# A change to a kernel

A Trainium2 kernel in raw Bass. Each change is traced through the code before it is run; then its result is given, and at the end why.

## The inputs

From the reference program:

~~~python
kernel_name = 'mk_dlrm_tower_d1_rec_r8_cf98f0'
~~~

The reference program's inputs, by name, type and shape:

~~~text
dense_ctx: float32 [1024, 16]
ids: int32 [1024, 39]
tbl_0: float32 [1250, 32]
tbl_1: float32 [12500, 32]
tbl_2: float32 [1000, 32]
tbl_3: float32 [1250, 32]
tbl_4: float32 [1000, 32]
tbl_5: float32 [1000, 32]
tbl_6: float32 [125000, 32]
tbl_7: float32 [1000, 32]
tbl_8: float32 [1250, 32]
tbl_9: float32 [1000, 32]
tbl_10: float32 [1000, 32]
tbl_11: float32 [1000, 32]
tbl_12: float32 [1250, 32]
tbl_13: float32 [12500, 32]
tbl_14: float32 [1250, 32]
tbl_15: float32 [125000, 32]
tbl_16: float32 [1250, 32]
tbl_17: float32 [12500, 32]
tbl_18: float32 [1250, 32]
tbl_19: float32 [1250, 32]
tbl_20: float32 [125000, 32]
tbl_21: float32 [12500, 32]
tbl_22: float32 [1000, 32]
tbl_23: float32 [125000, 32]
tbl_24: float32 [125000, 32]
tbl_25: float32 [1000, 32]
tbl_26: float32 [1000, 32]
tbl_27: float32 [1000, 32]
tbl_28: float32 [1000, 32]
tbl_29: float32 [1000, 32]
tbl_30: float32 [1000, 32]
tbl_31: float32 [1250, 32]
tbl_32: float32 [1000, 32]
tbl_33: float32 [125000, 32]
tbl_34: float32 [125000, 32]
tbl_35: float32 [12500, 32]
tbl_36: float32 [1000, 32]
tbl_37: float32 [12500, 32]
tbl_38: float32 [1000, 32]
W_top1: float32 [208, 512]
b_top1: float32 [512]
W_top2: float32 [512, 256]
b_top2: float32 [256]
W_top3: float32 [256, 1]
L0_rec_W1: float32 [1521, 128]
L0_rec_W2: float32 [2496, 128]
~~~

## The kernel

This version passes the check below. Parts that the changes do not touch are left out, as marked.

~~~python
from contextlib import ExitStack
import concourse.bass as bass
import numpy as np
from concourse import mybir
B = 1024
NF = 39
D = 32
K1 = 128
HALF = K1 // 2
HH = HALF // 2
K2 = 128
DC = 16
T1, T2 = 512, 256
P = 128
TILES = B // P
QUARTERS = 4
GT = 512
GB = GT // D
ACC = 256
QUAD = P // D
COPIES = P // NF
KX = COPIES * NF
HM = (NF + 1) // 2
IN_HALF = (HM, NF - HM)
GI = NF
GR = HALF + GI
GQ = 32
STEPS = P // QUAD
STEP = STEPS // QUARTERS
BLOCKS = [(0, 12, 0, 0, 0), (12, 24, 0, GQ, 0), (24, 36, 0, 2 * GQ, 0), (36, NF, 0, 3 * GQ, 0),
          (GQ, NF, GQ, 3 * GQ, NF - 36)]
GSLOTS = 12
NARR = 5
NPROD = 7
FIRST = 4
TURN_BEHIND = 2
ALU = mybir.AluOpType
ACT = mybir.ActivationFunctionType
AXIS = mybir.AxisListType
F32 = mybir.dt.float32
I32 = mybir.dt.int32
ARRAYS_OF = [(0, 1), (1, 2), (0, 2), (1, 3), (0, 3), (2, 3), (0, 4)]
LAST_USE = [max(k for k, of in enumerate(ARRAYS_OF) if a in of) for a in range(NARR)]
BASE_SETS = [(0, 1, 3, 10), (0, 4, 15, 20), (0, 6, 14, 27)]
LEFT_STEP = 17
HEAD = 2
EACH = 8
TURN_AT = (6, 11, 13)
WARM_UP = 6
GOES = 3
PART = NF // GOES
RING = 5
CUT = 2
def lookup_pairs(table_rows):
    fits = [f for f, rows in enumerate(table_rows) if rows % EACH == 0 and rows // EACH <= P]
    out = []
    for c in range(GOES):
        own = [f for f in fits if f // PART == c]
        out += [(own[i], own[i + 1]) for i in range(0, len(own) - 1, 2)]
    return out
def pieces():
    out = [(a, c * NF, base[a], NF) for a in range(1, 4) for c, base in enumerate(BASE_SETS)]
    return out + [(4, 0, LEFT_STEP, NF), (4, NF, 0, NF)]
def plan_products():
    fields = [[r % NF for r in range(KX)]] + [[None] * KX for _ in range(1, NARR)]
    for a, row, field, rows in pieces():
        fields[a][row:row + rows] = [(field + r) % NF for r in range(rows)]
    pair = [[(i, j) for i, j in zip(fields[a], fields[b]) if j is not None] for a, b in ARRAYS_OF]
    assert len({(min(p), max(p)) for rows in pair for p in rows}) == sum(map(len, pair)) == NF * (NF + 1) // 2
    return pair
ROWS_OF = [len(rows) for rows in plan_products()]
def constants():
    part = {"ident": np.eye(P, dtype=np.float32)}
    part["near"] = -(np.arange(P, dtype=np.float32)[:, None] + (EACH - 1) / (2 * EACH))
    part["row"] = np.tile(np.arange(EACH, dtype=np.float32), (P, 1))
    return part
def columns_of(part):
    at, out = 0, {}
    for name, a in part.items():
        out[name] = (at, at + a.shape[1])
        at += a.shape[1]
    return out, at
def build(nc, ap, out):
    cols, ncols = columns_of(constants())
    table_rows = [ap[f"tbl_{f}"].shape[0] for f in range(NF)]
    pairs = lookup_pairs(table_rows)
    lookups = [f for pair in pairs for f in pair]
    npairs = len(pairs)
    jobs = [(t, i) for t in range(HEAD) for i in range(npairs)]
    head_cuts = (0, 2, 5, npairs, npairs + (npairs + 1) // 2, len(jobs))
    table_cuts = list(range(0, npairs, 2)) + [npairs]
    with ExitStack() as ctx:
        def sb(name, shape, dt=F32):
            return ctx.enter_context(nc.sbuf_tensor(name, shape, dt))
        def bank(name):
            return ctx.enter_context(nc.psum_tensor(name, [P, 512], F32))
        def sem(name):
            return ctx.enter_context(nc.semaphore(name))
# ... lines 99 to 102 left out
        w_top1_z2 = sb("w_top1_z2", [P, T1])
        w_top1_z1 = sb("w_top1_z1", [HALF + DC, T1])
        w_top2 = sb("w_top2", [P, T1 // P, T2])
        w_top3 = sb("w_top3", [P, T2 // P])
        b_top1 = sb("b_top1", [P, T1 // P])
        b_top2 = sb("b_top2", [P, T2 // P])
        ids = sb("ids", [P, TILES, NF], I32)
        x = sb("x", [P, RING, PART, D])
        tok = sb("tok", [P, 2, STEPS, HALF + KX])
        x_apart = sb("x_apart", [P, 2, STEP, QUAD * GI])
        xt = sb("xt", [KX, 2, 2 * GT])
        arrays = sb("arrays", [KX, 2, NARR - 1, 2 * GT])
        prod = sb("prod", [P, 2, NPROD, 2 * GT])
        m_sum = sb("m_sum", [P, HM, P])
        g_sum = sb("g_sum", [P, GSLOTS, P])
        z2 = sb("z2", [P, P])
        z1_odd = sb("z1_odd", [HALF, P])
        small = sb("small", [P, 2, P])
        z1_dense = small[0:HALF + DC, :, :]
        y = small[3 * D:3 * D + 1, :, :]
        h1 = sb("h1", [P, T1 // P, P])
        h2 = sb("h2", [P, T2 // P, P])
        def rooms(of):
            taken = [0]
            def room(columns):
                taken[0] += columns
                assert taken[0] <= of.shape[-1]
                return of[:, taken[0] - columns:taken[0]]
            return room
        early = rooms(prod[:, 0, :, :].rearrange("p k n -> p (k n)"))
        late = rooms(prod[:, 1, :, :].rearrange("p k n -> p (k n)"))
        sums = rooms(m_sum[:, 0:HM - 1, :].rearrange("p m n -> p (m n)"))
        tables = late(len(lookups) * EACH * D).rearrange("p (f n) -> p f n", n=EACH * D)
        head_ids = [early(npairs * 2 * P), late(npairs * 2 * P)]
        one_hot = [sums(2 * P) for _ in range(2)]
        picked = [sums(2 * EACH * D) for _ in range(2)]
        row_of = late(HEAD * NF).bitcast(I32)
        row_mask = late(HEAD * NF * EACH).rearrange("p (t f c) -> p t f c", t=HEAD, c=EACH)
        w_pair_turned = early(NPROD * HALF).rearrange("p (k n) -> p k n", n=HALF)
        w_final1_turned = early(GSLOTS * HALF).rearrange("p (k n) -> p k n", n=HALF)
        def ids_of(lo, hi):
            t = lo // npairs
            return head_ids[t][:, (lo - t * npairs) * 2 * P:(hi - t * npairs) * 2 * P]
        acc = bank("acc")
        fresh = [bank("fresh0"), bank("fresh1")]
        misc = bank("misc")
        gram = ctx.enter_context(nc.psum_tensor("gram", [P, 4, 512], F32))
        last_z1 = gram[:, 0, :]
        last_h1 = [fresh[0][:, 0:P], fresh[1][:, 0:P], acc[:, 0:P], gram[:, 1, 0:P]]
        last_h2 = [misc[:, 0:P], gram[:, 2, 0:P]]
        def cf(name):
            return const[:, cols[name][0]:cols[name][1]]
        s_ids = sem("s_ids")
        s_head_ids = [sem(f"s_head_ids{i}") for i in range(len(head_cuts) - 1)]
        s_const = sem("s_const")
        s_table = [sem(f"s_table{i}") for i in range(len(table_cuts) - 1)]
        s_wpair = sem("s_wpair")
        s_wfinal1 = sem("s_wfinal1")
# ... lines 161 to 163 left out
        head_gathered = [sem(f"head_gathered{c}") for c in range(HEAD * GOES)]
        gathered = [sem(f"gathered{s}") for s in range(RING)]
# ... lines 166 to 169 left out
        rows_found = sem("rows_found")
        masks_ready = sem("masks_ready")
        one_hot_ready = sem("one_hot_ready")
        lookup_done = sem("lookup_done")
        picked_ready = sem("picked_ready")
        looked_up = sem("looked_up")
        fields_turned = sem("fields_turned")
        fields_copied = sem("fields_copied")
        apart_ready = sem("apart_ready")
        xtr_done = sem("xtr_done")
        xt_ready = sem("xt_ready")
        array_ready = [None] + [[sem(f"array_ready{a}_{s}") for s in range(2)] for a in range(1, NARR)]
        prod_ready = [sem(f"prod_ready{k}") for k in range(NPROD)]
        main_done = sem("main_done")
        hidden_turned = sem("hidden_turned")
        gram_done = [sem("gram_done_a"), sem("gram_done_b")]
        sums_kept = sem("sums_kept")
        last_kept = sem("last_kept")
# ... lines 188 to 201 left out
        y_ready = sem("y_ready")
        y_out = [sem("y_out0"), sem("y_out1")]
        block = ctx.enter_context(nc.Block())
        end = QUARTERS * TILES
        def jobs_up_to(t, c):
            return len([i for tile, i in jobs if tile < t or (tile == t and pairs[i][0] // PART <= c)])
        @block.sync
        def _(sp):
            sp.dma_start(ids[:, :, :], ap["ids"].rearrange("(t p) f -> p t f", p=P)).then_inc(s_ids, 16)
            def load_head_ids(i):
                lo, hi = head_cuts[i:i + 2]
                sp.dma_start(ids_of(lo, hi).bitcast(I32), ap["head_ids"][lo * 2 * P:hi * 2 * P].partition_broadcast(P))\
                  .then_inc(s_head_ids[i], 16)
            def load_tables(i):
                lo, hi = table_cuts[i:i + 2]
                sp.dma_start(tables[:, 2 * lo:2 * hi, :], ap["head_tables"][:, 2 * lo:2 * hi, :]).then_inc(s_table[i], 16)
            sp.dma_start(const[:, :], ap["const"]).then_inc(s_const, 16)
            for i in range(len(table_cuts) - 1):
                load_head_ids(i)
                load_tables(i)
            for i in range(len(table_cuts) - 1, len(head_cuts) - 1):
                load_head_ids(i)
            sp.dma_start(w_pair[:, :, :], ap["w_pair"]).then_inc(s_wpair, 16)
            sp.dma_start(w_pair_turned, ap["w_pair_turned"]).then_inc(s_wpair, 16)
            sp.dma_start(w_final1[:, :, :], ap["w_final1"]).then_inc(s_wfinal1, 16)
            sp.dma_start(w_final1_turned, ap["w_final1_turned"]).then_inc(s_wfinal1, 16)
            sp.dma_start(w_layer2[:, :, :], ap["w_layer2"]).then_inc(s_wlayer2, 16)
            sp.dma_start(w_top1_z1[0:HALF, :], ap["W_top1"][0:HALF, :]).then_inc(s_wtop, 16)
            sp.dma_start(w_top1_z2[:, :], ap["W_top1"][HALF:HALF + K2, :]).then_inc(s_wtop, 16)
            sp.dma_start(w_top1_z1[HALF:, :], ap["W_top1"][HALF + K2:, :]).then_inc(s_wtop, 16)
            sp.dma_start(w_top2[:, :, :], ap["W_top2"].rearrange("(k p) n -> p k n", p=P)).then_inc(s_wtop, 16)
            sp.dma_start(w_top3[:, :], ap["W_top3"]).then_inc(s_wtop, 16)
            sp.dma_start(b_top1[:, :], ap["b_top1"]).then_inc(s_wtop, 16)
            sp.dma_start(b_top2[:, :], ap["b_top2"]).then_inc(s_wtop, 16)
            def build_arrays(quarter):
                sp.wait_ge(xt_ready, 2 * (quarter + 1))
                for a, row, field, rows in pieces()[::2 if quarter < 2 else 1]:
                    if quarter >= 2:
                        sp.wait_ge(prod_ready[LAST_USE[a]], 2 * (quarter - 1))
                    sp.dma_start(arrays[row:row + rows, quarter % 2, a - 1, :], xt[field:field + rows, quarter % 2, :])\
                      .then_inc(array_ready[a][quarter % 2], 16)
            for quarter in range(end):
                build_arrays(quarter)
            sp.wait_ge(y_out[0], 16 * TILES // 2)
            sp.wait_ge(y_out[1], 16 * TILES // 2)
        @block.gpsimd
        def _(pool):
            pool.wait_ge(s_ids, 16)
            for t in range(TILES):
                for c in range(GOES):
                    part = GOES * t + c
                    if part >= RING:
                        pool.wait_ge(fields_turned, part - RING + 1)
                    for i in range(PART):
                        f = c * PART + i
                        if t < HEAD and f in lookups:
                            continue
                        pool.indirect_dma_start(
                            out=x[:, part % RING, i, :], out_offset=None, in_=ap[f"tbl_{f}"],
                            in_offset=bass.IndirectOffsetOnAxis(ap=ids[:, t, f:f + 1], axis=0),
                        ).then_inc(head_gathered[part] if t < HEAD else gathered[part % RING], 16)
        @block.tensor
        def _(pe):
            def look_up(at):
# ... lines 266 to 269 left out
                for k in range(2):
                    rows = table_rows[pairs[i][k]] // EACH
                    if at >= 2 and k == 0:
                        pe.wait_ge(picked_ready, at - 1)
                    last = nc.tensor.matmul(gram[:, at % 2, k * EACH * D:(k + 1) * EACH * D],
                                            one_hot[at % 2][0:rows, k * P:(k + 1) * P], tables[0:rows, 2 * i + k, :],
                                            start=True, stop=True)
                last.then_inc(lookup_done, 1)
            def transposes(quarter):
                t, q = divmod(quarter, QUARTERS)
                pe.wait_ge(fields_copied, 2 * (t + 1))
                for g in range(2):
                    if quarter >= 1:
                        pe.wait_ge(xt_ready, 2 * (quarter - 1) + g + 1)
                    for u in range(QUAD):
                        last = nc.tensor.transpose(fresh[g][0:KX, u * P:(u + 1) * P],
                                                   tok[:, t % 2, q * STEP + g * QUAD + u, HALF:], cf("ident"))
                    last.then_inc(xtr_done, 1)
            def hidden(quarter, k):
                if k == 0 and quarter >= 1:
                    pe.wait_ge(hidden_turned, quarter)
                rows = ROWS_OF[k]
                pe.wait_ge(prod_ready[k], 2 * quarter + 2)
                by_s = prod[0:rows, quarter % 2, k, :].rearrange("p (r s d) -> p s r d", s=QUAD, d=D)
                for half in range(2):
# ... lines 295 to 300 left out
            def gram_sums(quarter, g):
                t, q = divmod(quarter, QUARTERS)
                pe.wait_ge(hidden_turned, quarter + 1)
                pe.wait_ge(apart_ready, quarter + 1)
                if quarter == 0:
                    pe.wait_ge(picked_ready, len(jobs))
                else:
                    pe.wait_ge(sums_kept, quarter)
                for u in range(QUAD):
                    last = nc.tensor.matmul(gram[0:GR, 2 * g + u // 2, (u % 2) * QUAD * GI:(u % 2 + 1) * QUAD * GI],
                                            tok[:, t % 2, q * STEP + g * QUAD + u, 0:GR],
                                            x_apart[:, quarter % 2, g * QUAD + u, :], start=True, stop=True)
                last.then_inc(gram_done[g], 1)
            def layer2_z2(t):
                pe.wait_ge(sums_kept, QUARTERS * (t + 1) + (1 if t == TILES - 1 else 0))
                if t == 0:
                    pe.wait_ge(s_wlayer2, 16)
                for m in range(HM):
                    last = nc.tensor.matmul(misc[:, 0:P], w_layer2[:, m, :], m_sum[:, m, :],
                                            start=(m == 0), stop=(m == HM - 1))
                if t == TILES - 1:
                    last.then_inc(last_z2_done, 1)
            def layer2_z1(t, to=misc):
                if t == 0:
                    pe.wait_ge(final1_ready, 1)
                for m in range(GSLOTS):
                    c = m % 2
                    last = nc.tensor.matmul(to[c * HALF:(c + 1) * HALF, P:2 * P], w_final1[:, m, :],
                                            g_sum[:, m, :], start=(m < 2), stop=(m >= GSLOTS - 2))
                last.then_inc(z_done, 1)
# ... lines 331 to 342 left out
            def tower2(t):
                pe.wait_ge(h1_ready, t + 1)
                for c in range(T2 // P):
                    for k in range(T1 // P):
                        last = nc.tensor.matmul(misc[:, c * P:(c + 1) * P], w_top2[:, k, c * P:(c + 1) * P], h1[:, k, :],
                                                start=(k == 0), stop=(k == T1 // P - 1))
                last.then_inc(h2_done, 1)
            def tower3(t):
                pe.wait_ge(h2_ready, t + 1)
                for k in range(T2 // P):
                    last = nc.tensor.matmul(misc[0:1, 0:P], w_top3[:, k:k + 1], h2[:, k, :],
                                            start=(k == 0), stop=(k == T2 // P - 1))
                last.then_inc(y_done, 1)
# ... lines 356 to 365 left out
            for quarter in range(end):
# ... lines 367 to 376 left out
                if t >= 1 and q == 1:
                    layer2_z2(t - 1)
                    layer2_z1(t - 1)
                if t >= 1 and q == 2:
                    tower1(t - 1)
                if t >= 1 and q == 3:
                    tower2(t - 1)
                if 1 <= quarter < end - 1:
                    gram_sums(quarter - 1, 0)
                    gram_sums(quarter - 1, 1)
            def keep_warm(n):
                for _ in range(n):
                    nc.tensor.matmul(fresh[1][:, 0:P], cf("ident"), cf("ident"), start=True, stop=True)
            def last_tower1():
                pe.wait_ge(xt_ready, 2 * end)
                pe.wait_ge(z2_ready, TILES)
                pe.wait_ge(s_dense[(TILES - 1) % 2], 16 * (TILES // 2))
                for c in range(T1 // P):
                    nc.tensor.matmul(last_h1[c], w_top1_z2[:, c * P:(c + 1) * P], z2[:, :],
                                     start=True, stop=False)
                pe.wait_ge(z1_ready, TILES)
                for c in range(T1 // P):
                    nc.tensor.matmul(last_h1[c], w_top1_z1[:, c * P:(c + 1) * P],
                                     z1_dense[:, (TILES - 1) % 2, :], start=False, stop=True).then_inc(last_h1_done, 1)
            def last_tower2():
                for k in range(T1 // P):
                    pe.wait_ge(last_h1_ready[k % 2], k // 2 + 1)
                    for c in range(T2 // P):
                        last = nc.tensor.matmul(last_h2[c], w_top2[:, k, c * P:(c + 1) * P], h1[:, k, :],
                                                start=(k == 0), stop=(k == T1 // P - 1))
                last.then_inc(last_h2_done, 1)
            pe.wait_ge(xt_ready, 2 * end)
            keep_warm(3)
            tower3(TILES - 2)
# ... lines 411 to 424 left out
        def _(act):
            copy = ACT.Copy
            act.wait_ge(s_const, 16)
            def find_near(i):
                at = ids_of(*head_cuts[i:i + 2])
                act.wait_ge(s_head_ids[i], 16)
                nc.scalar.activation(at, at.bitcast(I32), ACT.Abs, bias=cf("near"), scale=1 / EACH).then_inc(near_ready, 1)
            def copy_fields(t, c0, c1):
                act.wait_ge(fields_turned, GOES * t + c1)
                lo, n = HALF + c0 * PART, (c1 - c0) * PART
                for k in range(1, COPIES):
                    last = nc.scalar.activation(tok[:, t % 2, :, lo + k * NF:lo + k * NF + n], tok[:, t % 2, :, lo:lo + n],
                                                copy)
                last.then_inc(fields_copied, 1)
            def set_apart(quarter):
                t, q = divmod(quarter, QUARTERS)
                act.wait_ge(fields_turned, GOES * (t + 1))
                if quarter == 0:
                    act.wait_ge(zeroed, 3)
                if quarter >= 2:
                    act.wait_ge(gram_done[1], quarter - 1)
                for s in range(QUAD):
                    last = nc.scalar.activation(
                        x_apart[s * D:(s + 1) * D, quarter % 2, :, s * GI:(s + 1) * GI],
                        tok[s * D:(s + 1) * D, t % 2, q * STEP:(q + 1) * STEP, HALF:GR], copy)
                last.then_inc(apart_ready, 1)
            def keep_transposes(quarter):
                for g in range(2):
                    act.wait_ge(xtr_done, 2 * quarter + g + 1)
                    if quarter >= 2:
                        act.wait_ge(prod_ready[LAST_USE[0]], 2 * (quarter - 1))
                    nc.scalar.activation(xt[:, quarter % 2, g * GT:(g + 1) * GT], fresh[g][0:KX, :], copy)\
                      .then_inc(xt_ready, 1)
            def keep_sums(quarter):
                act.wait_ge(gram_done[0], quarter + 1)
                act.wait_ge(gram_done[1], quarter + 1)
                if quarter == 0:
                    act.wait_ge(zeroed, 2)
                    act.wait_ge(looked_up, len(jobs))
                if quarter % QUARTERS == 0 and quarter >= QUARTERS:
                    act.wait_ge(z_done, quarter // QUARTERS)
                src = gram[:, :, 0:2 * QUAD * GI].rearrange("p h (b i) -> p i h b", i=GI)
                at = (quarter % QUARTERS) * 2 * GB
                for half, fields in enumerate(IN_HALF):
                    to = m_sum[half * HALF:(half + 1) * HALF, 0:fields, at:at + 2 * GB]
                    nc.scalar.activation(to.rearrange("p m (h b) -> p m h b", h=4),
                                         src[0:HALF, half * HM:half * HM + fields, :, :], copy)
                for lo, hi, row, part, slot in BLOCKS:
                    rows = min(GQ, NF - row)
                    to = g_sum[part:part + rows, slot:slot + hi - lo, at:at + 2 * GB]
                    last = nc.scalar.activation(to.rearrange("p m (h b) -> p m h b", h=4),
                                                src[HALF + row:HALF + row + rows, lo:hi, :, :], copy)
                last.then_inc(sums_kept, 1)
            def keep_last_m_sums(g):
                act.wait_ge(gram_done[g], end)
                src = gram[:, 2 * g:2 * g + 2, 0:2 * QUAD * GI].rearrange("p h (b i) -> p i h b", i=GI)
                at = (QUARTERS - 1) * 2 * GB + g * GB
                for half, fields in enumerate(IN_HALF):
                    to = m_sum[half * HALF:(half + 1) * HALF, 0:fields, at:at + GB]
                    last = nc.scalar.activation(to.rearrange("p m (h b) -> p m h b", h=2),
                                                src[0:HALF, half * HM:half * HM + fields, :, :], copy)
                last.then_inc(sums_kept, 1)
            def keep_z(t):
                act.wait_ge(z_done, t + 1)
                nc.scalar.activation(z1_odd[:, :], misc[HALF:P, P:2 * P], copy)
                nc.scalar.activation(z2[:, :], misc[:, 0:P], copy).then_inc(z2_ready, 1)
            def relu1(t):
                if t == 0:
                    act.wait_ge(s_wtop, 7 * 16)
                act.wait_ge(h1_done, t + 1)
                for c in range(T1 // P):
                    last = nc.scalar.activation(h1[:, c, :], misc[:, c * P:(c + 1) * P], ACT.Relu,
                                                bias=b_top1[:, c:c + 1])
                last.then_inc(h1_ready, 1)
            def relu2(t):
                act.wait_ge(h2_done, t + 1)
                for c in range(T2 // P):
                    last = nc.scalar.activation(h2[:, c, :], misc[:, c * P:(c + 1) * P], ACT.Relu,
                                                bias=b_top2[:, c:c + 1])
                last.then_inc(h2_ready, 1)
            def keep_y(t):
                act.wait_ge(y_done, t + 1)
                if t >= 2:
                    act.wait_ge(y_out[t % 2], 16 * (t // 2))
                nc.scalar.activation(y[0:1, t % 2, :].rearrange("p (s r) -> p r s", s=QUAD),
                                     misc[0:1, 0:P].rearrange("p (r s) -> p r s", s=QUAD), copy).then_inc(y_ready, 1)
            def load_dense(t):
                if t >= 2:
                    act.wait_ge(h1_done, t - 1)
                act.dma_start(z1_dense[HALF:, t % 2, :], ap["dense_t"][:, t * P:(t + 1) * P]).then_inc(s_dense[t % 2], 16)
            def store_y(t):
                act.wait_ge(y_ready, t + 1)
                act.dma_start(out[:, t * P:(t + 1) * P], y[0:1, t % 2, :]).then_inc(y_out[t % 2], 16)
            for i in range(len(head_cuts) - 1):
                find_near(i)
            copy_fields(0, 0, CUT)
            copy_fields(0, CUT, GOES)
            def build_half(quarter):
                act.wait_ge(xt_ready, 2 * (quarter + 1))
                for a, row, field, rows in pieces()[1::2]:
                    act.dma_start(arrays[row:row + rows, quarter % 2, a - 1, :], xt[field:field + rows, quarter % 2, :])\
                       .then_inc(array_ready[a][quarter % 2], 16)
            for quarter in range(2):
                keep_transposes(quarter)
                build_half(quarter)
            for quarter in range(end):
                t, q = divmod(quarter, QUARTERS)
                if q == 0:
                    load_dense(t)
                if quarter >= 2:
                    keep_sums(quarter - 2)
                if t + 1 < TILES and q == 2:
                    copy_fields(t + 1, CUT, GOES)
                set_apart(quarter)
                if t + 1 < TILES and q == 1:
                    copy_fields(t + 1, 0, CUT)
                if quarter + 2 < end:
                    keep_transposes(quarter + 2)
                if t >= 2 and q == 0:
                    keep_y(t - 2)
                    store_y(t - 2)
                if t >= 1 and q == 1:
                    keep_z(t - 1)
                if t >= 1 and q == 2:
# ... lines 549 to 558 left out
            nc.scalar.activation(z2[:, :], misc[:, 0:P], copy).then_inc(z2_ready, 1)
            act.wait_ge(z_done, TILES)
            nc.scalar.activation(z1_odd[:, :], last_z1[HALF:P, P:2 * P], copy).then_inc(last_z1_odd, 1)
            for c in range(0, T1 // P, 2):
# ... lines 563 to 565 left out
            act.wait_ge(last_h2_done, 1)
            nc.scalar.activation(h2[:, 0, :], last_h2[0], ACT.Relu, bias=b_top2[:, 0:1]).then_inc(last_h2_ready, 1)
            keep_y(TILES - 1)
            store_y(TILES - 1)
        @block.vector
        def _(dve):
            nc.vector.memset(m_sum[:, HM - 1, :], 0.0).then_inc(zeroed, 1)
            nc.vector.memset(g_sum[:, :, :], 0.0).then_inc(zeroed, 1)
            def find_rows():
                nc.vector.tensor_single_scalar(row_of, ids[:, 0:HEAD, :].rearrange("p t f -> p (t f)"), EACH - 1,
                                               ALU.bitwise_and).then_inc(rows_found, 1)
                dve.wait_ge(rows_found, 1)
                of = row_of.rearrange("p (t f c) -> p t f c", t=HEAD, c=1).to_broadcast([P, HEAD, NF, EACH])
                row = cf("row").rearrange("p (t f c) -> p t f c", t=1, f=1).to_broadcast([P, HEAD, NF, EACH])
                nc.vector.tensor_tensor(row_mask, of, row, ALU.is_equal).then_inc(masks_ready, 1)
            def match_ids(at):
                dve.wait_ge(near_ready, len([c for c in head_cuts if at >= c]))
                if at >= 2:
                    dve.wait_ge(lookup_done, at - 1)
                nc.vector.tensor_single_scalar(one_hot[at % 2], ids_of(at, at + 1), 0.5, ALU.is_lt)\
                  .then_inc(one_hot_ready, 1)
            def pick(at):
                t, i = jobs[at]
                f0, f1 = pairs[i]
                dve.wait_ge(lookup_done, at + 1)
                if at >= 2:
                    dve.wait_ge(looked_up, at - 1)
                mask = row_mask[:, t, f0:f1 + 1:f1 - f0, :].rearrange("p l (c d) -> p l c d", d=1)\
                                                           .to_broadcast([P, 2, EACH, D])
                nc.vector.tensor_tensor(picked[at % 2].rearrange("p (l c d) -> p l c d", l=2, c=EACH),
                                        gram[:, at % 2, :].rearrange("p (l c d) -> p l c d", l=2, c=EACH), mask, ALU.mult)\
                  .then_inc(picked_ready, 1)
            def keep_picked(at):
                t, i = jobs[at]
                f0, f1 = pairs[i]
                part = GOES * t + f0 // PART
                dve.wait_ge(picked_ready, at + 1)
                if part >= RING:
                    dve.wait_ge(fields_turned, part - RING + 1)
                i0, i1 = f0 % PART, f1 % PART
                nc.vector.tensor_reduce(x[:, part % RING, i0:i1 + 1:i1 - i0, :],
                                        picked[at % 2].rearrange("p (l c d) -> p l d c", l=2, c=EACH),
                                        AXIS.X, ALU.add).then_inc(looked_up, 1)
            def look_up(at):
                pick(at)
                if at + 2 < len(jobs):
                    match_ids(at + 2)
                keep_picked(at)
            def turn_fields(t, c):
                part = GOES * t + c
                if t < HEAD:
                    dve.wait_ge(head_gathered[part], 16 * len([i for i in range(PART) if c * PART + i not in lookups]))
                    dve.wait_ge(looked_up, jobs_up_to(t, c))
                else:
                    first = HEAD * GOES + (part - HEAD * GOES) % RING
                    dve.wait_ge(gathered[part % RING], 16 * PART * ((part - first) // RING + 1))
                if t >= 2:
                    dve.wait_ge(gram_done[1], QUARTERS * (t - 1))
                to = tok[:, t % 2, :, HALF + c * PART:HALF + (c + 1) * PART]
                nc.vector.transpose(to.rearrange("p r f -> p f r"), x[:, part % RING, :, :]).then_inc(fields_turned, 1)
            def turn_hidden(quarter):
                t, q = divmod(quarter, QUARTERS)
                dve.wait_ge(main_done, quarter + 1)
                for half in range(2):
                    last = nc.vector.transpose(tok[:, t % 2, q * STEP:(q + 1) * STEP, half * HH:(half + 1) * HH],
                                               acc[:, half * ACC:(half + 1) * ACC]
                                               .rearrange("p (r d) -> p r d", d=D))
                last.then_inc(hidden_turned, 1)
            def multiply(quarter, k):
                if k == 0:
                    dve.wait_ge(xt_ready, 2 * (quarter + 1))
                    if quarter == 1:
                        dve.wait_ge(looked_up, len(jobs))
                    if quarter >= 2:
                        dve.wait_ge(main_done, quarter - 1)
                else:
                    dve.wait_ge(prod_ready[k - 1], 2 * quarter + 2)
                rows = ROWS_OF[k]
                operands = []
                for of in ARRAYS_OF[k]:
                    if of:
                        loads = 16 * len([p for p in pieces() if p[0] == of])
                        dve.wait_ge(array_ready[of][quarter % 2], loads * (quarter // 2 + 1))
                        operands.append(arrays[0:rows, quarter % 2, of - 1, :])
                    else:
                        operands.append(xt[0:rows, quarter % 2, :])
                for g in range(2):
                    lo, hi = g * GT, (g + 1) * GT
                    nc.vector.tensor_tensor(prod[0:rows, quarter % 2, k, lo:hi], operands[0][:, lo:hi],
                                            operands[1][:, lo:hi], ALU.mult).then_inc(prod_ready[k], 1)
            def add_z1(t, of=misc):
                dve.wait_ge(z2_ready, t + 1)
                if t >= 2:
                    dve.wait_ge(h1_done, t - 1)
                nc.vector.tensor_tensor(z1_dense[0:HALF, t % 2, :], of[0:HALF, P:2 * P], z1_odd[:, :], ALU.add)\
                  .then_inc(z1_ready, 1)
            dve.wait_ge(s_const, 16)
            dve.wait_ge(s_ids, 16)
            find_rows()
            dve.wait_ge(masks_ready, 1)
            match_ids(0)
            match_ids(1)
            done = 0
            for c in range(GOES):
                for at in range(done, TURN_AT[c]):
                    look_up(at)
                done = TURN_AT[c]
                turn_fields(0, c)
            for at in range(done, done + 2):
                look_up(at)
            nc.vector.memset(x_apart[:, :, :, :], 0.0).then_inc(zeroed, 1)
            dve.wait_ge(s_wpair, 2 * 16)
            nc.vector.tensor_tensor(w_pair[:, :, :], w_pair[:, :, :], w_pair_turned, ALU.add).then_inc(w_ready, 1)
            dve.wait_ge(s_wfinal1, 2 * 16)
            nc.vector.tensor_tensor(w_final1[:, :, :], w_final1[:, :, :], w_final1_turned, ALU.add)\
              .then_inc(final1_ready, 1)
            for at in range(done + 2, len(jobs)):
                look_up(at)
            dve.wait_ge(one_hot_ready, len(jobs))
            dve.wait_ge(w_ready, 1)
            dve.wait_ge(final1_ready, 1)
            for k in range(NPROD):
                multiply(0, k)
            for quarter in range(end):
                t, q = divmod(quarter, QUARTERS)
                if t + 1 < TILES and q == 1:
                    for c in range(CUT):
                        turn_fields(t + 1, c)
                if t + 1 < TILES and q == 2:
                    for c in range(CUT, GOES):
                        turn_fields(t + 1, c)
                if quarter + 1 < end:
                    for k in range(NPROD):
                        multiply(quarter + 1, k)
                        if k == TURN_BEHIND:
                            turn_hidden(quarter)
                if t >= 1 and q == 1:
                    add_z1(t - 1)
            turn_hidden(end - 1)
            for g in range(2):
                dve.wait_ge(gram_done[g], end)
# ... lines 707 to 716 left out
            for c in range(1, T1 // P, 2):
                dve.wait_ge(last_h1_done, c + 1)
                nc.vector.tensor_scalar(h1[:, c, :], last_h1[c], b_top1[:, c:c + 1], 0.0,
                                        ALU.add, ALU.max).then_inc(last_h1_ready[1], 1)
            dve.wait_ge(last_h2_done, 1)
            nc.vector.tensor_scalar(h2[:, 1, :], last_h2[1], b_top2[:, 1:2], 0.0, ALU.add, ALU.max)\
              .then_inc(last_h2_ready, 1)
def kernel(**inputs):
    import concourse.bacc as bacc
    from concourse.bass_utils import run_bass_kernel_spmd
    def rows(a):
        return np.asarray(a)
    lookups = [f for pair in lookup_pairs([inputs[f"tbl_{f}"].shape[0] for f in range(NF)]) for f in pair]
# ... lines 730 to 744 left out
    for lo, hi, row, part, slot in BLOCKS:
        of = list(range(row, min(row + GQ, NF)))
        for c in range(lo, hi):
            w_final1[part:part + len(of), slot + c - lo] = w1[c, of, HALF:]
            if c >= GQ and row == 0:
                w_final1_turned[part:part + len(of), slot + c - lo] = w1[of, c, HALF:]
    dense = rows(inputs["dense_ctx"]).T.reshape(DC, TILES, QUAD, STEPS).transpose(0, 1, 3, 2)
    arrays = {
        "ids": rows(inputs["ids"]),
        "head_ids": np.concatenate([rows(inputs["ids"])[:P, lookups].T.reshape(-1),
                                    rows(inputs["ids"])[P:2 * P, lookups].T.reshape(-1)]),
        "const": np.concatenate(list(constants().values()), 1),
        "w_pair": w_pair, "w_pair_turned": w_pair_turned, "w_layer2": w_layer2, "w_final1": w_final1,
        "w_final1_turned": w_final1_turned,
        "W_top1": rows(inputs["W_top1"]), "W_top2": rows(inputs["W_top2"]),
        "W_top3": np.ascontiguousarray(rows(inputs["W_top3"]).reshape(T2 // P, P).T),
        "b_top1": np.ascontiguousarray(rows(inputs["b_top1"]).reshape(T1 // P, P).T),
        "b_top2": np.ascontiguousarray(rows(inputs["b_top2"]).reshape(T2 // P, P).T),
        "dense_t": np.ascontiguousarray(dense).reshape(DC, B),
    }
    for f in range(NF):
        arrays[f"tbl_{f}"] = rows(inputs[f"tbl_{f}"])
    head_tables = np.zeros((P, len(lookups), EACH * D), np.float32)
# ... lines 768 to 772 left out
    ap = {k: nc.dram_tensor(f"in_{k}", a.shape, mybir.dt.from_np(a.dtype), kind="ExternalInput").ap()
          for k, a in arrays.items()}
    out = nc.dram_tensor("out", (1, B), F32, kind="ExternalOutput").ap()
# ... lines 776 to 779 left out
~~~

## The check

Each version is built for the chip and then run in the instruction-level simulator with its race detector on. The run must end, and the outputs must be finite and agree with the reference within bounds. A version can fail by a data race, a semaphore race, a deadlock, NaN or inf, wrong values, a read of memory that it has not written, or a refusal by the build. The simulator fills memory that was never written with NaN and refuses most reads of bytes that still belong to an earlier tile. The race detector takes semaphore waits and drains, with what follows from them, as order. Queue order serves between TensorE's matmuls and transposes, except in the row-tile case below; on another engine it does not order a compute instruction's write after an earlier compute instruction's read, whatever the distance. It also counts as data races, when nothing orders them, two engines on one PSUM bank and 32-partition quadrant, reads included; two matmuls from different row tiles of one tiling mode into one bank and quadrant; and two Pool instructions in which different Q7 cores both read or both write the same 16 partitions, the cores being counted from each operand's start partition. A wait on an engine's compute instruction covers its earlier compute instructions. Most reads of SBUF or PSUM bytes last written under another tensor's name are refused, padding included.

## Change 1, to the kernel above

~~~diff
--- before.py
+++ after.py
@@ -34,12 +34,14 @@
 NPROD = 7
 FIRST = 4
 TURN_BEHIND = 2
+FIND_IN = 0
 ALU = mybir.AluOpType
 ACT = mybir.ActivationFunctionType
 AXIS = mybir.AxisListType
 F32 = mybir.dt.float32
 I32 = mybir.dt.int32
 ARRAYS_OF = [(0, 1), (1, 2), (0, 2), (1, 3), (0, 3), (2, 3), (0, 4)]
+ROOMS = [2] * (NARR - 1) + [1]
 LAST_USE = [max(k for k, of in enumerate(ARRAYS_OF) if a in of) for a in range(NARR)]
 BASE_SETS = [(0, 1, 3, 10), (0, 4, 15, 20), (0, 6, 14, 27)]
 LEFT_STEP = 17
@@ -87,6 +89,8 @@
     lookups = [f for pair in pairs for f in pair]
     npairs = len(pairs)
     jobs = [(t, i) for t in range(HEAD) for i in range(npairs)]
+    kept = pairs[-1]
+    assert kept[0] // PART == GOES - 1
     head_cuts = (0, 2, 5, npairs, npairs + (npairs + 1) // 2, len(jobs))
     table_cuts = list(range(0, npairs, 2)) + [npairs]
     with ExitStack() as ctx:
@@ -109,9 +113,15 @@
         ids = sb("ids", [P, TILES, NF], I32)
         x = sb("x", [P, RING, PART, D])
         tok = sb("tok", [P, 2, STEPS, HALF + KX])
+        kept_tables = sb("kept_tables", [P, 2, EACH * D])
+        kept_ids = sb("kept_ids", [P, 2 * P])
+        kept_mask = sb("kept_mask", [P, TILES - HEAD, 2, EACH])
+        kept_one_hot = sb("kept_one_hot", [P, 2 * P])
+        kept_picked = sb("kept_picked", [P, 2 * EACH * D])
         x_apart = sb("x_apart", [P, 2, STEP, QUAD * GI])
         xt = sb("xt", [KX, 2, 2 * GT])
-        arrays = sb("arrays", [KX, 2, NARR - 1, 2 * GT])
+        arrays = sb("arrays", [KX, 2, NARR - 2, 2 * GT])
+        left = sb("left", [KX, 2 * GT])
         prod = sb("prod", [P, 2, NPROD, 2 * GT])
         m_sum = sb("m_sum", [P, HM, P])
         g_sum = sb("g_sum", [P, GSLOTS, P])
@@ -137,6 +147,7 @@
         one_hot = [sums(2 * P) for _ in range(2)]
         picked = [sums(2 * EACH * D) for _ in range(2)]
         row_of = late(HEAD * NF).bitcast(I32)
+        kept_row_of = late(2 * (TILES - HEAD)).bitcast(I32)
         row_mask = late(HEAD * NF * EACH).rearrange("p (t f c) -> p t f c", t=HEAD, c=EACH)
         w_pair_turned = early(NPROD * HALF).rearrange("p (k n) -> p k n", n=HALF)
         w_final1_turned = early(GSLOTS * HALF).rearrange("p (k n) -> p k n", n=HALF)
@@ -150,6 +161,8 @@
         last_z1 = gram[:, 0, :]
         last_h1 = [fresh[0][:, 0:P], fresh[1][:, 0:P], acc[:, 0:P], gram[:, 1, 0:P]]
         last_h2 = [misc[:, 0:P], gram[:, 2, 0:P]]
+        def room_of(a, quarter):
+            return arrays[:, quarter % 2, a - 1] if a < NARR - 1 else left
         def cf(name):
             return const[:, cols[name][0]:cols[name][1]]
         s_ids = sem("s_ids")
@@ -173,12 +186,21 @@
         lookup_done = sem("lookup_done")
         picked_ready = sem("picked_ready")
         looked_up = sem("looked_up")
+        s_kept_tables = sem("s_kept_tables")
+        s_kept_ids = sem("s_kept_ids")
+        kept_rows_found = sem("kept_rows_found")
+        kept_mask_ready = sem("kept_mask_ready")
+        kept_near = sem("kept_near")
+        kept_one_hot_ready = sem("kept_one_hot_ready")
+        kept_found = sem("kept_found")
+        kept_picked_ready = sem("kept_picked_ready")
+        kept_looked_up = sem("kept_looked_up")
         fields_turned = sem("fields_turned")
         fields_copied = sem("fields_copied")
         apart_ready = sem("apart_ready")
         xtr_done = sem("xtr_done")
         xt_ready = sem("xt_ready")
-        array_ready = [None] + [[sem(f"array_ready{a}_{s}") for s in range(2)] for a in range(1, NARR)]
+        array_ready = [None] + [[sem(f"array_ready{a}_{s}") for s in range(ROOMS[a])] for a in range(1, NARR)]
         prod_ready = [sem(f"prod_ready{k}") for k in range(NPROD)]
         main_done = sem("main_done")
         hidden_turned = sem("hidden_turned")
@@ -205,6 +227,9 @@
         end = QUARTERS * TILES
         def jobs_up_to(t, c):
             return len([i for tile, i in jobs if tile < t or (tile == t and pairs[i][0] // PART <= c)])
+        def gathers_of(part):
+            t, c = divmod(part, GOES)
+            return PART - len([f for f in (lookups if t < HEAD else kept) if f // PART == c])
         @block.sync
         def _(sp):
             sp.dma_start(ids[:, :, :], ap["ids"].rearrange("(t p) f -> p t f", p=P)).then_inc(s_ids, 16)
@@ -225,6 +250,7 @@
             sp.dma_start(w_pair_turned, ap["w_pair_turned"]).then_inc(s_wpair, 16)
             sp.dma_start(w_final1[:, :, :], ap["w_final1"]).then_inc(s_wfinal1, 16)
             sp.dma_start(w_final1_turned, ap["w_final1_turned"]).then_inc(s_wfinal1, 16)
+            sp.dma_start(kept_tables[:, :, :], ap["head_tables"][:, len(lookups) - 2:, :]).then_inc(s_kept_tables, 16)
             sp.dma_start(w_layer2[:, :, :], ap["w_layer2"]).then_inc(s_wlayer2, 16)
             sp.dma_start(w_top1_z1[0:HALF, :], ap["W_top1"][0:HALF, :]).then_inc(s_wtop, 16)
             sp.dma_start(w_top1_z2[:, :], ap["W_top1"][HALF:HALF + K2, :]).then_inc(s_wtop, 16)
@@ -235,11 +261,11 @@
             sp.dma_start(b_top2[:, :], ap["b_top2"]).then_inc(s_wtop, 16)
             def build_arrays(quarter):
                 sp.wait_ge(xt_ready, 2 * (quarter + 1))
-                for a, row, field, rows in pieces()[::2 if quarter < 2 else 1]:
-                    if quarter >= 2:
-                        sp.wait_ge(prod_ready[LAST_USE[a]], 2 * (quarter - 1))
-                    sp.dma_start(arrays[row:row + rows, quarter % 2, a - 1, :], xt[field:field + rows, quarter % 2, :])\
-                      .then_inc(array_ready[a][quarter % 2], 16)
+                for a, row, field, rows in pieces():
+                    if quarter >= ROOMS[a]:
+                        sp.wait_ge(prod_ready[LAST_USE[a]], 2 * (quarter - ROOMS[a] + 1))
+                    sp.dma_start(room_of(a, quarter)[row:row + rows, :], xt[field:field + rows, quarter % 2, :])\
+                      .then_inc(array_ready[a][quarter % ROOMS[a]], 16)
             for quarter in range(end):
                 build_arrays(quarter)
             sp.wait_ge(y_out[0], 16 * TILES // 2)
@@ -254,7 +280,7 @@
                         pool.wait_ge(fields_turned, part - RING + 1)
                     for i in range(PART):
                         f = c * PART + i
-                        if t < HEAD and f in lookups:
+                        if f in (lookups if t < HEAD else kept):
                             continue
                         pool.indirect_dma_start(
                             out=x[:, part % RING, i, :], out_offset=None, in_=ap[f"tbl_{f}"],
@@ -275,9 +301,24 @@
                                             one_hot[at % 2][0:rows, k * P:(k + 1) * P], tables[0:rows, 2 * i + k, :],
                                             start=True, stop=True)
                 last.then_inc(lookup_done, 1)
+            def find_kept(t):
+                n = t - HEAD
+                if n == 0:
+                    pe.wait_ge(s_kept_tables, 16)
+                pe.wait_ge(kept_one_hot_ready, n + 1)
+                pe.wait_ge(xt_ready, 2 * (QUARTERS * (t - 1) + FIND_IN + 2) + 1)
+                for k in range(2):
+                    rows = table_rows[kept[k]] // EACH
+                    last = nc.tensor.matmul(fresh[0][:, k * EACH * D:(k + 1) * EACH * D],
+                                            kept_one_hot[0:rows, k * P:(k + 1) * P], kept_tables[0:rows, k, :],
+                                            start=True, stop=True)
+                last.then_inc(kept_found, 1)
             def transposes(quarter):
                 t, q = divmod(quarter, QUARTERS)
                 pe.wait_ge(fields_copied, 2 * (t + 1))
+                found = (quarter - FIND_IN - 3) // QUARTERS
+                if found >= 1:
+                    pe.wait_ge(kept_picked_ready, found)
                 for g in range(2):
                     if quarter >= 1:
                         pe.wait_ge(xt_ready, 2 * (quarter - 1) + g + 1)
@@ -384,6 +425,8 @@
                 if 1 <= quarter < end - 1:
                     gram_sums(quarter - 1, 0)
                     gram_sums(quarter - 1, 1)
+                if HEAD <= t + 1 < TILES and q == FIND_IN:
+                    find_kept(t + 1)
             def keep_warm(n):
                 for _ in range(n):
                     nc.tensor.matmul(fresh[1][:, 0:P], cf("ident"), cf("ident"), start=True, stop=True)
@@ -429,6 +472,16 @@
                 at = ids_of(*head_cuts[i:i + 2])
                 act.wait_ge(s_head_ids[i], 16)
                 nc.scalar.activation(at, at.bitcast(I32), ACT.Abs, bias=cf("near"), scale=1 / EACH).then_inc(near_ready, 1)
+            def load_kept_ids(t):
+                n = t - HEAD
+                if n >= 1:
+                    act.wait_ge(kept_one_hot_ready, n)
+                act.dma_start(kept_ids[:, :].bitcast(I32), ap["kept_ids"][n * 2 * P:(n + 1) * 2 * P].partition_broadcast(P))\
+                   .then_inc(s_kept_ids, 16)
+            def find_kept_near(t):
+                act.wait_ge(s_kept_ids, 16 * (t - HEAD + 1))
+                nc.scalar.activation(kept_ids[:, :], kept_ids[:, :].bitcast(I32), ACT.Abs, bias=cf("near"),
+                                     scale=1 / EACH).then_inc(kept_near, 1)
             def copy_fields(t, c0, c1):
                 act.wait_ge(fields_turned, GOES * t + c1)
                 lo, n = HALF + c0 * PART, (c1 - c0) * PART
@@ -519,23 +572,21 @@
                 find_near(i)
             copy_fields(0, 0, CUT)
             copy_fields(0, CUT, GOES)
-            def build_half(quarter):
-                act.wait_ge(xt_ready, 2 * (quarter + 1))
-                for a, row, field, rows in pieces()[1::2]:
-                    act.dma_start(arrays[row:row + rows, quarter % 2, a - 1, :], xt[field:field + rows, quarter % 2, :])\
-                       .then_inc(array_ready[a][quarter % 2], 16)
-            for quarter in range(2):
-                keep_transposes(quarter)
-                build_half(quarter)
+            keep_transposes(0)
+            keep_transposes(1)
             for quarter in range(end):
                 t, q = divmod(quarter, QUARTERS)
                 if q == 0:
                     load_dense(t)
+                if HEAD <= t + 2 < TILES and q == QUARTERS - 2:
+                    load_kept_ids(t + 2)
+                if HEAD <= t + 1 < TILES and q == 0:
+                    find_kept_near(t + 1)
                 if quarter >= 2:
                     keep_sums(quarter - 2)
+                set_apart(quarter)
                 if t + 1 < TILES and q == 2:
                     copy_fields(t + 1, CUT, GOES)
-                set_apart(quarter)
                 if t + 1 < TILES and q == 1:
                     copy_fields(t + 1, 0, CUT)
                 if quarter + 2 < end:
@@ -578,6 +629,43 @@
                 of = row_of.rearrange("p (t f c) -> p t f c", t=HEAD, c=1).to_broadcast([P, HEAD, NF, EACH])
                 row = cf("row").rearrange("p (t f c) -> p t f c", t=1, f=1).to_broadcast([P, HEAD, NF, EACH])
                 nc.vector.tensor_tensor(row_mask, of, row, ALU.is_equal).then_inc(masks_ready, 1)
+            def find_kept_rows():
+                f0, f1 = kept
+                of = kept_row_of.rearrange("p (t f) -> p t f", f=2)
+                nc.vector.tensor_single_scalar(of, ids[:, HEAD:, f0:f1 + 1:f1 - f0], EACH - 1, ALU.bitwise_and)\
+                  .then_inc(kept_rows_found, 1)
+                dve.wait_ge(kept_rows_found, 1)
+                row = cf("row").rearrange("p (t f c) -> p t f c", t=1, f=1).to_broadcast([P, TILES - HEAD, 2, EACH])
+                nc.vector.tensor_tensor(kept_mask[:, :, :, :], of.rearrange("p t (f c) -> p t f c", c=1)
+                                        .to_broadcast([P, TILES - HEAD, 2, EACH]), row, ALU.is_equal)\
+                  .then_inc(kept_mask_ready, 1)
+            def match_kept(t):
+                n = t - HEAD
+                dve.wait_ge(kept_near, n + 1)
+                if n >= 1:
+                    dve.wait_ge(kept_found, n)
+                nc.vector.tensor_single_scalar(kept_one_hot[:, :], kept_ids[:, :], 0.5, ALU.is_lt)\
+                  .then_inc(kept_one_hot_ready, 1)
+            def pick_kept(t):
+                n = t - HEAD
+                dve.wait_ge(kept_found, n + 1)
+                if n == 0:
+                    dve.wait_ge(kept_mask_ready, 1)
+                else:
+                    dve.wait_ge(kept_looked_up, n)
+                mask = kept_mask[:, n, :, :].rearrange("p l (c d) -> p l c d", d=1).to_broadcast([P, 2, EACH, D])
+                nc.vector.tensor_tensor(kept_picked[:, :].rearrange("p (l c d) -> p l c d", l=2, c=EACH),
+                                        fresh[0][:, :].rearrange("p (l c d) -> p l c d", l=2, c=EACH), mask, ALU.mult)\
+                  .then_inc(kept_picked_ready, 1)
+            def keep_kept(t):
+                n = t - HEAD
+                part = GOES * t + GOES - 1
+                dve.wait_ge(kept_picked_ready, n + 1)
+                dve.wait_ge(fields_turned, part - RING + 1)
+                i0, i1 = kept[0] % PART, kept[1] % PART
+                nc.vector.tensor_reduce(x[:, part % RING, i0:i1 + 1:i1 - i0, :],
+                                        kept_picked[:, :].rearrange("p (l c d) -> p l d c", l=2, c=EACH),
+                                        AXIS.X, ALU.add).then_inc(kept_looked_up, 1)
             def match_ids(at):
                 dve.wait_ge(near_ready, len([c for c in head_cuts if at >= c]))
                 if at >= 2:
@@ -614,11 +702,13 @@
             def turn_fields(t, c):
                 part = GOES * t + c
                 if t < HEAD:
-                    dve.wait_ge(head_gathered[part], 16 * len([i for i in range(PART) if c * PART + i not in lookups]))
+                    dve.wait_ge(head_gathered[part], 16 * gathers_of(part))
                     dve.wait_ge(looked_up, jobs_up_to(t, c))
                 else:
                     first = HEAD * GOES + (part - HEAD * GOES) % RING
-                    dve.wait_ge(gathered[part % RING], 16 * PART * ((part - first) // RING + 1))
+                    dve.wait_ge(gathered[part % RING], 16 * sum(gathers_of(p) for p in range(first, part + 1, RING)))
+                    if c == GOES - 1:
+                        dve.wait_ge(kept_looked_up, t - HEAD + 1)
                 if t >= 2:
                     dve.wait_ge(gram_done[1], QUARTERS * (t - 1))
                 to = tok[:, t % 2, :, HALF + c * PART:HALF + (c + 1) * PART]
@@ -638,15 +728,13 @@
                         dve.wait_ge(looked_up, len(jobs))
                     if quarter >= 2:
                         dve.wait_ge(main_done, quarter - 1)
-                else:
-                    dve.wait_ge(prod_ready[k - 1], 2 * quarter + 2)
                 rows = ROWS_OF[k]
                 operands = []
                 for of in ARRAYS_OF[k]:
                     if of:
                         loads = 16 * len([p for p in pieces() if p[0] == of])
-                        dve.wait_ge(array_ready[of][quarter % 2], loads * (quarter // 2 + 1))
-                        operands.append(arrays[0:rows, quarter % 2, of - 1, :])
+                        dve.wait_ge(array_ready[of][quarter % ROOMS[of]], loads * (quarter // ROOMS[of] + 1))
+                        operands.append(room_of(of, quarter)[0:rows, :])
                     else:
                         operands.append(xt[0:rows, quarter % 2, :])
                 for g in range(2):
@@ -662,6 +750,7 @@
             dve.wait_ge(s_const, 16)
             dve.wait_ge(s_ids, 16)
             find_rows()
+            find_kept_rows()
             dve.wait_ge(masks_ready, 1)
             match_ids(0)
             match_ids(1)
@@ -697,6 +786,12 @@
                 if quarter + 1 < end:
                     for k in range(NPROD):
                         multiply(quarter + 1, k)
+                        if HEAD <= t + 1 < TILES and q == FIND_IN + 1 and k == 0:
+                            pick_kept(t + 1)
+                        if HEAD <= t + 1 < TILES and q == FIND_IN + 1 and k == 1:
+                            keep_kept(t + 1)
+                        if HEAD <= t + 1 < TILES and q == FIND_IN and k == TURN_BEHIND:
+                            match_kept(t + 1)
                         if k == TURN_BEHIND:
                             turn_hidden(quarter)
                 if t >= 1 and q == 1:
@@ -753,6 +848,8 @@
         "ids": rows(inputs["ids"]),
         "head_ids": np.concatenate([rows(inputs["ids"])[:P, lookups].T.reshape(-1),
                                     rows(inputs["ids"])[P:2 * P, lookups].T.reshape(-1)]),
+        "kept_ids": np.concatenate([rows(inputs["ids"])[t * P:(t + 1) * P, lookups[-2:]].T.reshape(-1)
+                                    for t in range(HEAD, TILES)]),
         "const": np.concatenate(list(constants().values()), 1),
         "w_pair": w_pair, "w_pair_turned": w_pair_turned, "w_layer2": w_layer2, "w_final1": w_final1,
         "w_final1_turned": w_final1_turned,
~~~

### Trace

1. The diff in order.
   - New constants: `FIND_IN = 0`, `ROOMS = [2,2,2,2,1]`, `kept = pairs[-1]`.
   - SBUF: five `kept_*` tensors added, `arrays` cut to three arrays, new single-slot `left`, and `kept_row_of` in `late` (inside `prod[:,1]`).
   - `room_of`, nine semaphores, and `array_ready[4]` with one slot.
   - `gathers_of`; one SP load of `kept_tables`; `build_arrays` now issues all pieces.
   - The pool skips the kept fields.
   - PE: `find_kept` into `fresh[0]`, and a wait in `transposes`.
   - ACT: `load_kept_ids` and `find_kept_near`; `build_half` removed; `set_apart` moved earlier.
   - DVE: `find_kept_rows`, `match_kept`, `pick_kept`, `keep_kept`; new counts in `turn_fields`; the `prod_ready[k-1]` wait removed.
   - Host: `kept_ids`.

2. Does SBUF still fit? Bytes per partition, with the hidden tensors (partly left out) sized from their uses:
   - const 548, w_pair 1792, w_final1 3072, w_layer2 10240
   - w_top1 2048+2048, w_top2 4096, small weights 32
   - ids 1248, x 8320, tok 46336, x_apart 9984, xt 8192
   - arrays 24576, left 4096, prod 57344
   - m_sum 10240, g_sum 6144, z2 512, z1_odd 512, small 1024, h1 2048, h2 1024
   - kept tensors 2048+1024+384+1024+2048 = 6528

   The total is 212004. The Trainium skill on SBUF gives about 208 KiB usable, which is 212992. Rounding four small tensors up to 32 bytes adds 92, so it fits with several hundred bytes spare. PSUM still holds eight banks.

3. Does `late` hold 12 more columns? It has 7168. The lookup loop runs to 15 of `len(jobs)`, so `npairs` is at least 8. The old rooms take 768·npairs + 702, so it is at most 8. With 8 the total is 6858. It closes.

4. Can `multiply(1, k)` overwrite `kept_row_of` while its reader is open? The reader increments `kept_mask_ready`, which is first waited at quarter 5. However, `keep_picked(at)` waits on `picked_ready`, incremented by a later DVE instruction, and a wait on an instruction covers its earlier ones. This closes before any product. The read-after-write inside `find_kept_rows` has `dve.wait_ge(kept_rows_found, 1)`.

5. Array slots. For `a = 4`, quarter 1 waits `prod_ready[6] >= 2`, which is both halves of quarter 0. Quarter 31 waits 62. `multiply(q, 6)` waits `array_ready[4][0] >= 32*(q+1)`. The next increments start only after that product, so the semaphore is not shared between in-flight quarters. For arrays 1 to 3, quarter 2 waits `prod_ready[LAST_USE] >= 2`, as before. All DMAs now come from SP, and quarters 0 and 1 cover every piece. Sound.

6. Was the removed `prod_ready[k-1]` wait guarding anything? Each `k` writes its own part of `prod`. The PE readers of quarter-2 are covered by `main_done` at `k == 0`. `xt` is rewritten after `prod_ready[6]`, which covers the earlier DVE instructions and the array DMAs they waited for. Nothing depended on it.

7. The `kept_*` buffers.
   - Ids for t=2 load at quarter 2, ACT waits 16, and `near` is computed in place. The load for t=3 waits `kept_one_hot_ready >= 1`.
   - `match_kept` with n ≥ 1 waits `kept_found >= n` before overwriting the one-hot.
   - `pick_kept` waits `kept_looked_up >= n` before overwriting `kept_picked`.
   - `kept_tables` is fully written from a zero-filled host array and waited on at n = 0.

   No race appears.

8. `x` slots. `keep_kept(2)` has part 8 and waits `fields_turned >= 4`, so part 3, the slot's previous user, is turned. Pool writes only the other fields. `turn_fields` sums `gathers_of` over p = first, first+5, and so on, and for c=2 waits `kept_looked_up >= t-1`. The pick for tile t is at q=1 and the turn at q=2. Counts agree. The moved `set_apart` keeps its own waits and touches no new bytes.

9. Bank `fresh[0]`. `find_kept(2)` is issued in quarter 4 and waits `xt_ready >= 2*(4+0+2)+1 = 13`, so ACT has copied quarter 6's first half. PE then writes, `kept_found` becomes 1, and DVE reads it in quarter 5. The next writer, `transposes(7)`, has `found = (7-0-3)//4 = 1` and waits for one pick. ACT, PE and DVE are ordered on the bank. Does that wait form a cycle? The pick follows `multiply(6,0)`, which needs `xt_ready` 14 and `main_done` 5. Neither needs `transposes(7)`. The exact PE order is partly left out, but no cycle follows from the printed lines.

10. A middle trip and the last one. The increments come only from `pick_kept(t + 1)` under `HEAD <= t + 1 < TILES and q == FIND_IN + 1 and k == 0`. With `TILES = 1024 // 128 = 8`, t runs 1 to 6, so there are six picks for tiles 2 to 7. `transposes(15)` has found = 3, and the third pick is at quarter 13: met. `transposes(27)` has found = 24//4 = 6, and the sixth pick is at quarter 25: met. `transposes(28)`, (29) and (30) also give 6.

11. `transposes(31)` has `found = (31 - 0 - 3) // 4 = 28 // 4 = 7`, so PE executes `pe.wait_ge(kept_picked_ready, 7)`. At t = 7 the guard needs 8 < 8, which is false, so there is no seventh pick and no `find_kept(8)`. Nothing clamps `found`: the only test is `if found >= 1`. The semaphore stays at 6.

12. Is `transposes(31)` certainly called? Its calls are in lines left out. However, ACT runs `keep_transposes(quarter + 2)` for `quarter + 2 < end`, hence for 31, and waits `xtr_done >= 64`. Only `transposes` increments `xtr_done`, twice per call, so 32 calls are needed. PE also waits `xt_ready >= 2*end = 64`. The call takes the real quarter, because it slices `tok` by `divmod(quarter, QUARTERS)`. With the call PE stops on 7; without it ACT would stop on 64.

13. Consequences: ACT waits for quarter 31's transposes, `xt_ready` stays at 62, SP waits for 64 in `build_arrays(31)`, and DVE waits in `multiply(31, 0)`. The final outputs are never stored.

14. Weighing. Space is tight but within the limit, and the traced buffers and banks are ordered. The fault certain on every schedule is the unguarded last wait: seven picks asked for and six made. Nothing met earlier was found to fail, so the forecast is a hang near the end of the run.

Verdict before the run: it deadlocks (chance of passing: 3 in 100).

### Result

The version deadlocked.

~~~text
DeadlockException: Deadlock detected!
simulate(): machine quiescent with 5 timeline(s) still parked — deadlock:
  Core 0: PE is stuck at I-4736 (EventSemaphore, just before kernel.py:326): kept_picked_ready (Sem145) is 6 and must be >= 7. Everything found on this core that adds to it has run; DVE I-6993 (TensorTensor, kernel.py:657) is the last in program order.
  Core 0: DVE is stuck at I-7145 (EventSemaphore, just before kernel.py:748): z2_ready (Sem180) is 6 and must be >= 7. ACT I-5878 (Activation, kernel.py:543) would add 1, but comes 5 instructions after I-5871, where ACT is stuck; 1 more instruction would add to it.
  Core 0: PL is stuck at I-7215 (EventSemaphore, just after kernel.py:285): barrier_Pool_Activation_PE_DVE_SP_gather (Sem96) is 0 and must be >= 4. ACT I-7206 (Drain, just after kernel.py:570) would add 1, but comes 62 instructions after I-5871, where ACT is stuck; 3 more instructions would add to it.
  Core 0: ACT is stuck at I-5871 (EventSemaphore, just before kernel.py:509): xtr_done (Sem150) is 62 and must be >= 63. PE I-4740 (Matmult, kernel.py:326) would add 1, but comes 4 instructions after I-4736, where PE is stuck; 1 more instruction would add to it.
  Core 0: SP is stuck at I-770 (EventSemaphore, just before kernel.py:267): xt_ready (Sem151) is 62 and must be >= 64. ACT I-5872 (Activation, kernel.py:509) would add 1, but comes 1 instruction after I-5871, where ACT is stuck; 1 more instruction would add to it.
~~~

## Trying a fix

Step 11 found this fault: PE's wait at I-4736 is that step's unmade seventh pick, with `kept_picked_ready` at 6 and 7 required; the other four engines stand behind it. A repair must cap `found` at the picks made, `TILES - HEAD`, and keep the earlier waits.

~~~diff
--- before.py
+++ after.py
@@ -317,5 +317,5 @@
                 t, q = divmod(quarter, QUARTERS)
                 pe.wait_ge(fields_copied, 2 * (t + 1))
-                found = (quarter - FIND_IN - 3) // QUARTERS
+                found = min((quarter - FIND_IN - 3) // QUARTERS, TILES - HEAD)
                 if found >= 1:
                     pe.wait_ge(kept_picked_ready, found)
~~~

The cap is 8 - 2 = 6, so `transposes(31)` asks for the sixth pick, already made at quarter 25; values for quarters up to 30 stay as they were. No later `find_kept` writes `fresh[0]`, so no order on that bank is lost. The patch adds no space or semaphore. What remains is the tail, which the hang hid, and races or wrong values there or in the kept lookups; the printed waits show none. Chance of passing: 90 in 100.

The patched version passed the check.

The pass confirms that the capped wait is met and that no other fault shows in the tail, which the hang had hidden; the patched version was not run on a chip. The patch cures the fault and gives up nothing of the change: quarters up to 30 keep their wait values, and quarter 31 still waits for the sixth pick, the last read of a kept lookup in `fresh[0]`. The words "must cap" above are too strict: a repair could also leave out the wait at quarter 31, since quarters 27 to 30 already wait for the sixth pick (not run).

## Why change 1 failed

A wait for a value above the total of all increments can never be met. The rule comes from the code and the message. A chip would hang too (not run); the Trainium skill on debugging hangs lists unsatisfiable semaphore waits as a cause. Before the change `transposes` had no wait on picks: its printed waits were on `fields_copied` and `xt_ready`, whose increments reach the last quarter's values.

The trace in hindsight. Steps 10 and 11 decided it.

Two side statements are false.
- Step 13: "DVE waits in `multiply(31, 0)`". That call belongs to quarter 30 of the loop. DVE stops one quarter earlier, in `add_z1(6)` of quarter 29, on `z2_ready`.
- Step 12: "without it ACT would stop on 64". With 31 calls `xtr_done` would be 62, so the stop would be at the first half's wait, for 63.

The call `transposes(31)` is in left-out lines; step 12 inferred it from printed waits, and the message settles it. Steps 2 and 9 also leaned on left-out lines: hidden tensor sizes, and the PE order. The program ran, so the space fits, and the patched version shows that step 9's waits close no cycle.

To carry over. When a wait's value is computed from a loop index while its increments sit under a guard that stops before the loop ends, compare the value asked for on the last trip with the total number of increments.
